# A change to a kernel

A Trainium2 kernel in raw Bass. Each change is traced through the code before it is run; then its result is given, and at the end why.

## The inputs

The reference program's inputs, by name, type and shape:

~~~text
x: float32 [8, 128, 512]
ctx_4096: float32 [8, 128, 512]
mask_BxSxS2_bk0: bool [8, 128, 128]
L0_attn_Wqkv: float32 [512, 384]
L0_attn_bqkv: float32 [384]
L0_attn_Wo: float32 [128, 512]
L0_attn_bo: float32 [512]
L0_xattn_position_bias: float32 [32, 128, 128]
L0_xattn_ln_weight: float32 [512]
L0_xattn_w_q: float32 [4096, 512]
L0_xattn_w_k: float32 [4096, 512]
L0_xattn_w_v: float32 [4096, 512]
L0_xattn_w_out: float32 [512, 4096]
L0_ffn_base_W: float32 [512, 512]
L0_ffn_router_W: float32 [8, 512]
L0_ffn_lora_A: float32 [8, 512, 16]
L0_ffn_lora_B: float32 [8, 16, 512]
~~~

## The kernel

This version passes the check below. Parts that the changes do not touch are left out, as marked.

~~~python
from contextlib import ExitStack
import concourse.bass as bass
from concourse import mybir
ALU = mybir.AluOpType
ACT = mybir.ActivationFunctionType
AX = mybir.AxisListType
F32 = mybir.dt.float32
F32R = mybir.dt.float32r
P = 128
B = 8
C = 512
KC = C // P
T = B * P
HEADS = 32
PAIR = 2
GROUPS = HEADS // PAIR
HALF = B // 2
BANK = 512
QUAD = 32
FFN_PARTS = 4
# ... lines 21 to 23 left out
QKV_COLS, OUT_COLS = slice(0, KC * 3 * P), slice(KC * 3 * P, KC * 3 * P + C)
# ... lines 25 to 28 left out
SLOTS = 7
A11_AT, S_C, S_D, A_LAST = slice(0, 1), slice(1, 3), slice(3, 5), slice(5, 7)
PIECE = PAIR * C
QKA, WV, WO, QKB = range(4)
Q_COLS, K_COLS = slice(0, C), slice(C, 2 * C)
LOOPED = 2 * (GROUPS - 2)
V1, V0, K0, Q0, K1 = range(LOOPED, LOOPED + 5)
FIRST = K1
# ... lines 37 to 40 left out
def decoder_kernel(nc, x, ctx_t, mask, w_qkv, b_qkv, w_o, b_o, ln_w, pos_bias, weights, w_base, w_routed, w_lora_b,
                   out):
    with ExitStack() as ctx:
# ... lines 44 to 48 left out
        def put(name, at, shape, dt=F32):
            return nc.alloc_sbuf_tensor_at(name, shape, dt, offset=at)
        def sb(name, shape, dt=F32):
# ... lines 52 to 54 left out
            return put(name, region(n), shape, dt)
        def sem(name):
            return ctx.enter_context(nc.semaphore(name))
        KB = 1024
        acc = sb("acc", [P, B, C])
        ctx_at, x_at = region(56 * KB), region(56 * KB)
        w_at, raw_at, st_at, rows_at, turn_at = (region(k * KB) for k in (28, 8, 16, 16, 8))
        tok_shape = [P, SLOTS, 2, BANK]
        tok_raw, tok = [], []
        for name, at in (("ctx", ctx_at), ("x", x_at)):
            tok.append([put(f"{name}_hi", at, tok_shape, F32R), put(f"{name}_lo", at + 28 * KB, tok_shape, F32R)])
            tok_raw.append(put(f"{name}_raw", at + 28 * KB, tok_shape))
        OF_CTX, OF_X = 0, 1
        w_shape = [P, SLOTS, 2 * P]
        w = [[put(f"w{p}_hi", w_at + 14 * KB * p, w_shape, F32R),
              put(f"w{p}_lo", w_at + 14 * KB * p + 7 * KB, w_shape, F32R)] for p in range(2)]
        w_sum = [put(f"w{p}_sum", w_at + 14 * KB * p + 7 * KB, w_shape) for p in range(2)]
        raw = [put(f"raw{p}", raw_at + 4 * KB * p, [P, 4, 2 * P]) for p in range(2)]
        last_raw = [t[:, :, :].rearrange("p (i j) n -> p i j n", i=PAIR)[:, :, 1, :] for t in raw]
        st = [put(f"st{p}", st_at + 8 * KB * p, [P, PAIR, 2, BANK]) for p in range(2)]
        turned = put("turned", turn_at, [P, PAIR, B, 4, QUAD])
        rows = put("rows", rows_at, [P, B, C])
        xt = [put("xt_hi", x_at, [P, KC, T], F32R), put("xt_lo", x_at + 16 * KB, [P, KC, T], F32R)]
        wq = [put("wq_hi", x_at + 32 * KB, [P, KC * 3 * P + C], F32R),
              put("wq_lo", x_at + 40 * KB, [P, KC * 3 * P + C], F32R)]
        ot0 = [put("ot0_hi", x_at + 48 * KB, [P, T], F32R), put("ot0_lo", x_at + 52 * KB, [P, T], F32R)]
        raw_a = put("raw_a", turn_at, [P, KC * 3 * P + C])
        qt0, kt0, vt0 = (put(n, rows_at + 4 * KB * i, [P, T]) for i, n in enumerate(("qt0", "kt0", "vt0")))
        probs0 = put("probs0", rows_at + 12 * KB, [P, B, P])
        probs0_t = put("probs0_t", turn_at + 2 * KB, [P, B, P])
        b_o_rows = put("b_o_rows", rows_at, [P, C])
        bias_mask = [put(f"bias_mask{j}", rows_at + 4 * KB * j, [P, B, P]) for j in range(PAIR)]
        mask_add = put("mask_add", rows_at + 8 * KB, [P, B, P])
        bias = put("bias", rows_at + 12 * KB, [P, PAIR, P])
        mask_raw = put("mask_raw", rows_at + 14 * KB, [P, B, P], mask.dtype)
# ... lines 90 to 95 stand in the diff
        by_block = [t[:, :, :].rearrange("p b n -> p (b n)").rearrange("p (c b q) -> p c b q", c=4, b=B)
                    for t in probs]
        weighed = [put("weighed0", w_at + 26 * KB, [P, HALF, P]), put("weighed1", rows_at + 14 * KB, [P, HALF, P])]
        ot = [put("ot_hi", ctx_at + 12 * KB, [P, PAIR, T], F32R), put("ot_lo", ctx_at + 20 * KB, [P, PAIR, T], F32R)]
        ffn_cols = KC * C + KC * ROUTED + C
        ffn = [put("ffn_hi", ctx_at + 28 * KB, [P, ffn_cols], F32R),
               put("ffn_lo", ctx_at + 42 * KB, [P, ffn_cols], F32R)]
        ffn_raw = put("ffn_raw", ctx_at + 42 * KB, [P, ffn_cols])
# ... lines 104 to 108 left out
        earlier = sb("earlier", [P, NE, NE])
# ... lines 110 to 132 left out
        base_s = [t[:, 0:KC * C].rearrange("p (c n) -> p c n", c=KC) for t in ffn]
        routed_s = [t[:, KC * C:KC * (C + ROUTED)].rearrange("p (c n) -> p c n", c=KC) for t in ffn]
        lora_b_s = [t[:, KC * (C + ROUTED):ffn_cols] for t in ffn]
        keys = nc.dram_tensor("keys", [GROUPS, P, PAIR * T], F32).ap()
        values = nc.dram_tensor("values", [GROUPS, QUAD, PAIR * B, 4, 4, QUAD], F32).ap()
        by_blocks = nc.dram_tensor("by_blocks", [PAIR, 4, QUAD, 4, B * QUAD], F32).ap()
        bank = [ctx.enter_context(nc.psum_tensor(f"bank{i}", [P, BANK], F32)) for i in range(8)]
        QK, SC, TO, VO = bank[0:2], bank[2:4], bank[4:6], bank[6:8]
# ... lines 141 to 143 left out
        LAST_OUT = (SC + QK + VO) + SC
# ... lines 145 to 147 left out
        raw_o_loaded = sem("raw_o_loaded")
        small_loaded = sem("small_loaded")
        b_o_loaded = sem("b_o_loaded")
        ctx_loaded = [sem(f"ctx_loaded{s}") for s in range(4)]
        raw_loaded = [sem(f"raw_loaded{p}") for p in range(2)]
        mask_loaded = sem("mask_loaded")
        bias_loaded = sem("bias_loaded")
# ... lines 155 to 161 stand in the diff
        stored = sem("stored")
        ident_ready = sem("ident_ready")
        const_step = sem("const_step")
        consts_ready = sem("consts_ready")
        stats_step = sem("stats_step")
        spread_step = sem("spread_step")
        spread_ready = sem("spread_ready")
# ... lines 169 to 196 left out
        product_done = sem("product_done")
# ... lines 198 to 203 left out
        wo_hi_ready = sem("wo_hi_ready")
        wo_lo_ready = sem("wo_lo_ready")
        scores_done = sem("scores_done")
# ... lines 207 to 212 left out
        probs_turned = sem("probs_turned")
        blocks_turned = sem("blocks_turned")
        probs_t0_copied = sem("probs_t0_copied")
        probs_t1_copied = sem("probs_t1_copied")
        pv_done = sem("pv_done")
        ot_hi_ready = sem("ot_hi_ready")
        ot_lo_ready = sem("ot_lo_ready")
        out_done = sem("out_done")
        out_added = sem("out_added")
# ... lines 222 to 237 left out
        def cols(i, n=P):
            return slice(n * i, n * (i + 1))
# ... lines 240 to 243 left out
        def _(sp):
# ... lines 245 to 249 left out
            def fetch_heads(p, g, part):
                for i in range(PAIR):
                    sp.dma_start(raw[p][:, 2 * i:2 * i + 2, :].rearrange("p j n -> p (j n)"),
                                 weights[g, (QKA, QKB)[i], :, part]).then_inc(raw_loaded[p], 16)
# ... lines 254 to 258 left out
            def fetch_out(g):
                for i in range(PAIR):
                    sp.dma_start(raw_o[:, cols(i, C)], weights[g, WO, :, cols(i, C)]).then_inc(raw_loaded[1], 16)
            def fetch_ctx(n, slot, k, j):
                sp.dma_start(tok_raw[OF_CTX][:, slot, :, :],
                             ctx_t[:, 2 * k:2 * k + 2, cols(j, BANK)]).then_inc(ctx_loaded[n], 16)
# ... lines 265 to 273 left out
            sp.wait_ge(scores_done, 2)
            sp.dma_start(b_o_rows[:, :], b_o.partition_broadcast(P)).then_inc(b_o_loaded, 16)
            def store_keys(k):
                sp.wait_ge(dve_took, 6 * k + 3)
                sp.wait_ge(act_took, 8 * k + 4)
                sp.dma_start(keys[k + 2], st[0][:, :, :, :].rearrange("p i j n -> p (i j n)")).then_inc(k_stored, 16)
# ... lines 280 to 285 left out
            def ahead(k, first=False):
                if not first:
# ... lines 288 to 294 left out
            ahead(0, first=True)
# ... lines 296 to 302 left out
            with sp.Fori(7, GROUPS - 4) as k:
# ... lines 304 to 313 left out
            store_values(GROUPS - 3, GROUPS - 1)
            sp.wait_ge(w_lo_ready[1], 2 * V0 + 2)
            fetch_heads(1, 0, Q_COLS)
            store_values(GROUPS - 2, 1)
            sp.wait_ge(w_lo_ready[0], 2 * K0 + 4)
            fetch_heads(0, 1, K_COLS)
# ... lines 320 to 327 stand in the diff
                                 values[g, :, :, a, :, :].rearrange("q b d n -> q b (d n)")).then_inc(v_loaded, 16)
            def fetch_bias(g):
                sp.wait_ge(bias_mask_ready, PAIR * g)
                sp.dma_start(bias[:, :, :], pos_bias[g]).then_inc(bias_loaded, 16)
            def store_blocks(g, j):
                sp.wait_ge(blocks_turned, 2 * (PAIR * g + j) + 2)
                sp.dma_start(by_blocks[j].rearrange("a k c n -> (a k) (c n)"),
                             by_block[j].rearrange("p c b q -> p (c b q)")).then_inc(blocks_stored[j], 16)
            def load_probs_t(g, j):
                sp.wait_ge(blocks_stored[j], 16 * g + 16)
                if not isinstance(g, int) or g:
                    sp.wait_ge(pv_done, 2 * PAIR * g + 2 * j)
                for c in range(4):
                    sp.dma_start(probs_t[j][cols(c, QUAD), :, :, :].rearrange("k a b q -> k a (b q)"),
                                 by_blocks[j, :, :, c, :].rearrange("a k n -> k a n")
                                 ).then_inc(probs_t_loaded[j], 16)
            def fetch_queries(g):
                sp.wait_ge(w_lo_ready[0], 4 * (Q_USE + g))
                fetch_heads(0, g, Q_COLS)
# ... lines 347 to 355 stand in the diff
            sp.wait_ge(w_lo_ready[0], 2 * K1 + 4)
            fetch_heads(0, 1, Q_COLS)
            store_blocks(0, 0)
# ... lines 359 to 366 stand in the diff
            def fetch_ffn():
                n = 0
                for src, width in ((w_base, KC * C), (w_routed, KC * ROUTED), (w_lora_b, C)):
# ... lines 370 to 384 stand in the diff
                if first:
                    fetch_ffn()
            refill(1, first=True)
            with sp.Fori(2, GROUPS - 2) as g:
                refill(g)
            refill(GROUPS - 2, ahead=1)
# ... lines 391 to 397 left out
        def _(pool):
# ... lines 399 to 428 left out
            def sum_weights(p, m, free=None, between=None):
                if free is not None:
                    pool.wait_ge(product_done, free[0])
# ... lines 432 to 439 left out
                if free is not None:
                    pool.wait_ge(product_done, free[1])
# ... lines 442 to 444 left out
            def sum_for(n):
                sum_weights(n % 2, n // 2, (SLOTS * (n - 1),) * 2)
            def sum_for_queries(g, between=None):
                done = SLOTS * (FIRST + g - 1)
                sum_weights(0, Q_USE + g, (done + 3, done + 5), between)
            def add_mask(g, j):
                pool.wait_ge(bias_loaded, 16 * (g + 1))
                if not isinstance(g, int) or g:
                    pool.wait_ge(scores_biased, 2 * (PAIR * g + j))
# ... lines 454 to 463 stand in the diff
            root(0, half(1), spans(0, 1))
            sum_weights(0, 0)
            pool.wait_ge(w_o_hi_ready, 1)
            pool.tensor_tensor(wq[1][:, OUT_COLS], raw_a[:, OUT_COLS], wq[0][:, OUT_COLS].bitcast(F32),
                               ALU.subtract).then_inc(w_o_lo_ready, 1)
            sum_weights(1, 0)
# ... lines 470 to 479 left out
            with pool.Fori(11, GROUPS - 2) as k:
                sum_weights(0, k, (SLOTS * (2 * k - 1),) * 2)
                sum_weights(1, k, (SLOTS * 2 * k,) * 2)
            for n in (V1, V0, K0, Q0, K1):
                sum_for(n)
            def normalise_probs(g, j, last=False):
                for i in range(2):
                    pool.wait_ge(scale_ready, 2 * (PAIR * g + j) + i + 1)
                    s = PAIR * g + j
                    if last and j:
                        pool.wait_ge(probs_turned, 2 + i + 1)
                    elif not isinstance(s, int) or s:
                        pool.wait_ge(blocks_turned, 2 * s - 1 + i)
                    pool.tensor_tensor(weighed[i][:, :, :], probs[j][:, half(i), :],
                                       row_scale[:, j, half(i)].unsqueeze(2).to_broadcast([P, HALF, P]),
# ... lines 495 to 502 stand in the diff
                at = cols(i, ffn_cols // FFN_PARTS)
                pool.tensor_tensor(ffn[1][:, at], ffn_raw[:, at], ffn[0][:, at].bitcast(F32),
                                   ALU.subtract).then_inc(ffn_lo_ready, 1)
            def pair(g, then=None, last=False):
                if not last:
                    sum_for_queries(g + 1)
# ... lines 509 to 522 stand in the diff
            root(2, half(1), spans(2, 1))
        @block.tensor
        def _(pe):
            def three_pass(out_ap, pairs, start=True, stop=True, again=False):
                n = len(pairs) * 3
                k = 0
                for lhs, rhs in pairs:
                    for a, b in ((0, 0), (0, 1), (1, 0)):
                        ins = pe.matmul(out_ap, lhs[a], rhs[b], start=start and k == 0, stop=stop and k == n - 1,
                                        skip_group_check=again)
                        k += 1
                return ins
            def turn_rows(layer, i):
                if i == 0 and layer:
                    pe.wait_ge(out_added, (0, B, B * (GROUPS + 1) - HALF)[layer])
# ... lines 538 to 558 left out
            def follow_rows(out_ap, lhs, i):
                for c in range(KC):
                    pe.wait_ge(xt_lo_ready, KC * i + c + 1)
                    ins = three_pass(out_ap, [(lhs(c), [s[:, c, cols(i, BANK)] for s in xt])],
                                     start=(c == 0), stop=(c == KC - 1))
                return ins
            def project_qkv(i, parts=(0, 1, 2)):
                for part in parts:
                    n = 3 * i + part
                    if n >= 2:
                        pe.wait_ge(qkv_copied, n - 1)
                    follow_rows(QK[n % 2][:, :], lambda c: [s[:, c, cols(part)] for s in w_qkv_s],
# ... lines 571 to 576 left out
            def scores(i, q, k):
                for t in range(HALF):
                    ins = pe.matmul(SC[i][:, cols(t)], q(HALF * i + t), k(HALF * i + t), start=True, stop=True)
                ins.then_inc(scores_done, 1)
            def own_scores(i):
                scores(i, lambda b: qt0[:, cols(b)], lambda b: kt0[:, cols(b)])
            def turn_probs(s, of, halves=(0, 1)):
                for i in halves:
# ... lines 585 to 588 left out
            def weigh_values(s, values_of, turned_probs, halves=(0, 1)):
                for i in halves:
                    pe.wait_ge((probs_t0_copied, probs_t1_copied)[i], s + 1)
# ... lines 592 to 598 left out
            def own_out(i):
                pe.wait_ge(ot_lo_ready, i + 1)
                pe.wait_ge(w_o_lo_ready, 1)
                for b in range(HALF * i, HALF * (i + 1)):
                    if i:
                        pe.wait_ge(out_added, b - HALF + 1)
                    elif b == len(SC):
                        pe.wait_ge(values_copied, 2)
                    three_pass(OWN_OUT[b][:, :], [([s[:, cols(b)] for s in ot0], w_o_s)]).then_inc(out_done, 1)
            def project(n, p, m, of, slots=range(SLOTS), odd=False, same=False, follow=None):
                y, other = (QK[1], QK[0]) if odd else (QK[0], QK[1])
                for s in slots:
# ... lines 611 to 624 left out
                    to = (y, other, y, other, y, other, y)[s]
                    three_pass(to[:, :],
                               [([h[:, s, cols(k)] for h in w[p]], [h[:, s, k, :] for h in tok[of]])
                                for k in range(2)], start=s in (0, 1, 5), again=True).then_inc(product_done, 1)
            def project_ctx(n, slots=range(SLOTS), **kw):
                project(n, n % 2, n // 2, OF_CTX, slots, odd=n % 2 == 1, **kw)
            def head_scores(g, j):
                s = PAIR * g + j + 1
                if j == 0 and (not isinstance(g, int) or g):
                    pe.wait_ge(out_added, B * g - 2)
# ... lines 635 to 641 stand in the diff
                    pe.wait_ge(probs_t_loaded[j], 64 * g + 64)
# ... lines 643 to 649 stand in the diff
                        b = HALF * i + t
                        ins = pe.matmul(TO[i][:, cols(t)], v[:, j, b, :], probs_t[j][:, :, b, :], start=True, stop=True)
                    ins.then_inc(pv_done, 1)
            def turn_last_probs(j):
                for i in range(2):
                    pe.wait_ge(probs_ready, 2 * (HEADS - 1 + j) + i + 1)
                    for t in range(HALF):
                        ins = pe.transpose(QK[i][:, cols(t)], weighed[i][:, t, :], ident[:, :])
                    ins.then_inc(probs_turned, 1)
            def project_out(g, some=range(B)):
                pe.wait_ge(wo_lo_ready, g + 1)
                for b in some:
                    if b == 0:
                        pe.wait_ge(ot_lo_ready, 2 + 2 * PAIR * g + 3)
                        pe.wait_ge(out_added, B * (g + 1))
                    elif b == 2:
                        pe.wait_ge(ot_lo_ready, 2 + 2 * PAIR * g + 4)
                    elif b == 4:
                        pe.wait_ge(scores_biased, 2 + 2 * PAIR * (g + 2))
                    elif b >= 6:
                        pe.wait_ge(out_added, B * (g + 1) + b - 5)
                    three_pass(OUT[b][:, :],
                               [([s[:, j, cols(b)] for s in ot], [s[:, j, :] for s in wo])
                                for j in range(PAIR)]).then_inc(out_done, 1)
# ... lines 674 to 706 left out
            with pe.Fori(7, GROUPS - 2) as k:
# ... lines 708 to 711 left out
            def project_queries(g, slots):
                project(FIRST + g, 0, Q_USE + g, OF_X, slots, same=True)
            pe.wait_ge(x_lo_ready, SLOTS)
# ... lines 715 to 718 left out
            project_ctx(K1, (0, 1))
            head_scores(0, 1)
            project_ctx(K1, range(2, SLOTS))
            def pair(g, first=False, last=False):
                project_queries(g, range(4))
                weigh_head_values(g - 1, 0)
# ... lines 725 to 733 stand in the diff
                    project_out(g - 1, range(6))
                    turn_last_probs(0)
                    project_out(g - 1, (6, 7))
                else:
                    project_out(g - 1)
            pair(1, first=True)
            with pe.Fori(2, GROUPS - 1) as g:
                pair(g)
            pair(GROUPS - 1, last=True)
# ... lines 743 to 749 stand in the diff
                pe.wait_ge(wo_lo_ready, GROUPS)
                pe.wait_ge(out_added, B * g + 6)
                pe.wait_ge(scores_biased, 2 * HEADS + 2)
                pe.wait_ge(ot_lo_ready, 2 * HEADS)
                part(0, 0)
                part(1, 0)
# ... lines 756 to 770 stand in the diff
                for pair_of in range(2):
                    for c in range(KC):
                        if pair_of == 0:
                            pe.wait_ge(xt_lo_ready, 2 * KC + KC * i + c + 1)
                        for n in range(2):
                            ins = three_pass(VO[n][:, slice(ROUTED_AT * pair_of, ROUTED_AT * pair_of + ROUTED)],
# ... lines 777 to 779 left out
            def base_out(i, some):
                for t in some:
# ... lines 782 to 786 left out
                    three_pass(BASE[t][:, :],
# ... lines 788 to 794 left out
            def lora(i):
                pe.wait_ge(mid_lo_ready, i + 1)
                for t in range(HALF):
                    b = HALF * i + t
                    three_pass(BASE[t][:, :], [([s[:, 0, cols(b)] for s in ot], lora_b_s)],
                               start=False).then_inc(ffn_done, 1)
            turn_rows(2, 0)
            pe.wait_ge(ffn_lo_ready, FFN_PARTS)
            pe.wait_ge(out_added, B * (GROUPS + 1))
# ... lines 804 to 815 left out
        def _(act):
            def split_rows(layer, i):
                for c in range(KC):
                    act.wait_ge(rows_t_done, 2 * KC * layer + KC * i + c + 1)
                    act.activation(xt[0][:, c, cols(i, BANK)], ROWS_T[layer][c][:, :], ACT.Copy,
# ... lines 821 to 827 left out
            def normalise(layer, i, some, last=True):
# ... lines 829 to 832 left out
                if last:
# ... lines 834 to 841 left out
            def copy_probs_t(s, to):
                act.wait_ge(probs_turned, 2 * s + 1)
                act.copy(to[:, half(0), :], tiles(TO[0])).then_inc(probs_t0_copied, 1)
            def split_out(s, to, halves=(0, 1)):
                for i in halves:
                    act.wait_ge(pv_done, 2 * s + i + 1)
                    act.copy(to(i), TO[i][:, :]).then_inc(ot_hi_ready, 1)
            def split_head_out(g, j):
                split_out(PAIR * g + j + 1, lambda i: ot[0][:, j, cols(i, BANK)])
            def copy_qkv(i, part):
                act.wait_ge(qkv_done, 3 * i + part + 1)
                act.activation((qt0, kt0, vt0)[part][:, cols(i, BANK)], QK[(3 * i + part) % 2][:, :], ACT.Identity,
                               bias=b_qkv_cols[:, part:part + 1]).then_inc(qkv_copied, 1)
            def ctx_high(slot):
# ... lines 856 to 860 left out
                act.copy(tok[OF_CTX][0][:, slot, :, :], tok_raw[OF_CTX][:, slot, :, :]).then_inc(ctx_hi_ready, 1)
            def x_high(slot):
# ... lines 863 to 866 left out
                act.copy(tok[OF_X][0][:, slot, :, :], tok_raw[OF_X][:, slot, :, :]).then_inc(x_hi_ready, 1)
            def high(p, m, part, free=None):
                if free is not None:
                    act.wait_ge(product_done, free)
                if part in (0, 3):
                    act.wait_ge(raw_loaded[p], 32 * (m + 1))
                else:
                    act.wait_ge(w_made[p], 4 * m + 2 * part)
                at = (A11_AT, S_C, S_D, A_LAST)[part]
                of = (raw[p][:, 0:1, :], w_sum[p][:, S_C, :], w_sum[p][:, S_D, :], last_raw[p])[part]
                act.copy(w[p][0][:, at, :], of).then_inc(w_hi_ready[p], 1)
            def take(n, which, to, odd=False):
                y, other = (QK[1], QK[0]) if odd else (QK[0], QK[1])
                slot = (0, 1, 2, 6)[which]
                act.wait_ge(product_done, SLOTS * n + slot + 1)
                i, j = ((0, 0), (1, 1), (0, 1), (1, 0))[which]
                act.copy(to[:, i, j, :], (y, other, y, y)[which][:, :]).then_inc(act_took, 1)
            act.wait_ge(raw_qkv_loaded, 16)
            act.copy(wq[0][:, QKV_COLS], raw_a[:, QKV_COLS]).then_inc(w_qkv_hi_ready, 1)
            split_rows(0, 0)
            act.wait_ge(raw_o_loaded, 16)
            act.copy(wq[0][:, OUT_COLS], raw_a[:, OUT_COLS]).then_inc(w_o_hi_ready, 1)
# ... lines 889 to 916 left out
            split_out(0, lambda i: ot0[0][:, cols(i, BANK)], (0,))
# ... lines 918 to 921 left out
            high(0, 1, 0, SLOTS)
            take(1, 1, st[1], odd=True)
            split_out(0, lambda i: ot0[0][:, cols(i, BANK)], (1,))
# ... lines 925 to 929 left out
            def take_first(n, k, of, then=None):
                odd, p = of == 1, 1 - of
                high(p, k, 0, SLOTS * n)
# ... lines 933 to 957 left out
            with act.Fori(9, GROUPS - 2) as k:
                keys_taken(k)
                values_taken(k)
            def take_last(n, of, odd=False, prepare=True):
                p, m = (n + 1) % 2, (n + 1) // 2
                for which in range(4):
                    if prepare:
                        high(p, m, which, SLOTS * n)
                    take(n, which, st[of], odd)
            act.wait_ge(k_stored, 16 * (GROUPS - 2))
            take_last(V1, 0)
            act.wait_ge(v_turned, 4 * (GROUPS - 2))
            take_last(V0, 1, odd=True)
            act.wait_ge(v_turned, 4 * (GROUPS - 1))
# ... lines 972 to 980 stand in the diff
            exponentials(1, 0, probs[0], 0)
            act.wait_ge(scores_done, 6)
            take(K1, 0, kt)
            take(K1, 1, kt)
            exponentials(1, 0, probs[0], 1)
            take(K1, 2, kt)
            high_for_queries(1, (0, 1))
            exponentials(2, 1, probs[1], 0)
            take(K1, 3, kt)
            high_for_queries(1, (2, 3))
            exponentials(2, 1, probs[1], 1)
            def pair(g, then=None, first=False, last=False):
                n = FIRST + g
                act.wait_ge(scores_done, 2 * PAIR * g + 2)
                take(n, 0, qt)
                take(n, 1, qt)
                take(n, 2, qt)
                if first:
                    high_out(0)
                split_head_out(g - 1, 0)
                take(n, 3, qt)
                if not last:
                    high_for_queries(g + 1, (0,))
                split_head_out(g - 1, 1)
                for i in range(2):
                    exponentials(PAIR * g + 1, 0, probs[0], i)
                if not last:
                    high_for_queries(g + 1, (1,))
                for i in range(2):
                    exponentials(PAIR * g + 2, 1, probs[1], i)
# ... lines 1011 to 1019 stand in the diff
                act.wait_ge(ffn_loaded, 48)
                at = cols(i, ffn_cols // FFN_PARTS)
                act.copy(ffn[0][:, at], ffn_raw[:, at]).then_inc(ffn_hi_ready, 1)
            def copy_last_probs(j):
# ... lines 1024 to 1032 stand in the diff
            copy_last_probs(1)
            split_head_out(GROUPS - 1, 1)
            normalise(2, 0, (0, 1))
            def split_last_rows(i):
                for c in range(KC):
                    act.wait_ge(rows_t_done, 4 * KC + KC * i + c + 1)
                    act.activation(xt[0][:, c, cols(i, BANK)], ROWS_T[2][c][:, :], ACT.Copy,
# ... lines 1040 to 1043 left out
            for i in range(2):
# ... lines 1045 to 1047 left out
                act.copy(ot[0][:, 0, cols(i, BANK)], TO[i][:, :]).then_inc(mid_hi_ready, 1)
        @block.vector
        def _(dve):
            def add_out(n, b, banks=None):
                dve.wait_ge(out_done, B * n + b + 1)
                of = (banks or OUT)[b]
                dve.tensor_tensor(acc[:, b, :], of[:, :], acc[:, b, :], ALU.add).then_inc(out_added, 1)
            def row_stats(layer, b):
                if layer == 0:
                    dve.wait_ge(x_loaded[b], 16)
                else:
                    dve.wait_ge(out_added, (0, 0, B * GROUPS)[layer] + b + 1)
# ... lines 1060 to 1096 left out
            def split_rows(layer, i, chunks=range(KC)):
                of_layer = {0: 0, 2: 1}[layer]
                for c in chunks:
                    dve.wait_ge(xt_hi_ready, 2 * KC * of_layer + KC * i + c + 1)
                    of, hi = ROWS_T[layer][c][:, :], xt[0][:, c, cols(i, BANK)].bitcast(F32)
                    dve.tensor_tensor(xt[1][:, c, cols(i, BANK)], of, hi, ALU.subtract).then_inc(xt_lo_ready, 1)
            def own_scores(i):
                dve.wait_ge(scores_done, i + 1)
                dve.tensor_scalar(probs0[:, half(i), :], tiles(SC[i]), SCORE_SCALE, None,
                                  ALU.mult).then_inc(scores_biased, 1)
            def take_scores(g, j, i):
                s = PAIR * g + j + 1
                dve.wait_ge(scores_done, 2 * s + i + 1)
# ... lines 1110 to 1126 left out
            def row_scales(g, j, i):
                s = PAIR * g + j + 1
                dve.wait_ge(exp_done, 2 * s + i + 1)
                dve.reciprocal(inv[:, j, half(i)], sums[:, j, half(i)]).then_inc(inv_ready, 1)
                dve.wait_ge(inv_ready, 2 * s + i + 1)
                dve.tensor_tensor(row_scale[:, j, half(i)], inv[:, j, half(i)], has_key[:, half(i)],
                                  ALU.mult).then_inc(scale_ready, 1)
            def copy_probs_t(s, to):
                dve.wait_ge(probs_turned, 2 * s + 2)
                dve.tensor_copy(to[:, half(1), :], tiles(TO[1])).then_inc(probs_t1_copied, 1)
# ... lines 1137 to 1141 left out
            def copy_last_probs(j):
                dve.wait_ge(probs_turned, 2 + 2 * j + 2)
                dve.tensor_copy(probs_t[j][:, :, half(1), :].rearrange("p a b q -> p b a q"),
                                QK[1][:, :].rearrange("p (b a q) -> p b a q", b=HALF, a=4)).then_inc(probs_t1_copied, 1)
            def split_out(s, hi, lo, halves=(0, 1)):
                for i in halves:
                    dve.wait_ge(ot_hi_ready, 2 * s + i + 1)
# ... lines 1149 to 1156 stand in the diff
                dve.wait_ge(w_hi_ready[p], 4 * m + part + 1)
                if part == 1:
                    dve.wait_ge(w_made[p], 4 * m + 3)
                dve.tensor_tensor(w[p][1][:, at, :], of, w[p][0][:, at, :].bitcast(F32),
                                  ALU.subtract).then_inc(w_lo_ready[p], 1)
            def take(n, which, to, odd=False):
                y, other = (QK[1], QK[0]) if odd else (QK[0], QK[1])
                dve.wait_ge(product_done, SLOTS * n + which + 4)
                dve.wait_ge(act_took, 4 * n + (3, 2, 1)[which])
                i, j = ((0, 1), (1, 1), (0, 0))[which]
                dve.tensor_tensor(to[:, i, j, :], (other, y, other)[which][:, :], to[:, i, j, :],
                                  ALU.add).then_inc(dve_took, 1)
            def ctx_sum(i):
# ... lines 1170 to 1175 left out
                to, a, b = ((1, 6, 0), (2, 3, 1), (4, 3, 6), (6, 5, 2))[i]
                dve.tensor_tensor(t[:, to, :, :], t[:, a, :, :], t[:, b, :, :], ALU.subtract).then_inc(ctx_made, 1)
# ... lines 1178 to 1202 left out
            def copy_values(i):
                dve.wait_ge(values_turned, i + 1)
                dve.tensor_copy(vt0[:, cols(i, BANK)], VO[i][:, :]).then_inc(values_copied, 1)
# ... lines 1206 to 1228 left out
            for part in range(4):
                low(1, 0, part)
# ... lines 1231 to 1238 left out
            for part in range(4):
                low(0, 1, part)
# ... lines 1241 to 1255 left out
            def lows(p, m):
                for part in range(4):
                    low(p, m, part)
# ... lines 1259 to 1276 left out
            def x_sum(*which):
                t = tok_raw[OF_X]
                dve.wait_ge(x_rows_copied, 2 * KC)
                for i in which:
                    if i in (1, 3):
                        dve.wait_ge(x_made, i)
                    to, a, b = ((1, 6, 0), (2, 3, 1), (4, 3, 6), (6, 5, 2))[i]
                    dve.tensor_tensor(t[:, to, :, :], t[:, a, :, :], t[:, b, :, :], ALU.subtract).then_inc(x_made, 1)
# ... lines 1285 to 1311 left out
            with dve.Fori(11, GROUPS - 2) as k:
# ... lines 1313 to 1325 left out
            def low_for_queries(g, part):
                low(0, Q_USE + g, part)
            for j in range(PAIR):
                dve.wait_ge(product_done, SLOTS * K1 + j + 1)
                for i in range(2):
                    take_scores(0, j, i)
                for i in range(2):
                    maxima(j + 1, j, probs[j], i)
# ... lines 1334 to 1356 stand in the diff
                take(n, 2, qt)
                for i in range(2):
                    take_scores(g, 0, i)
                for i in range(2):
                    maxima(PAIR * g + 1, 0, probs[0], i)
# ... lines 1362 to 1370 stand in the diff
                if not last:
                    turn_probs(g, 0, 0)
                    turn_probs(g, 0, 1)
                add_out(g, 2)
                if not last:
                    low_for_queries(g + 1, 0)
                add_out(g, 3)
                row_scales(g, 1, 0)
                row_scales(g, 1, 1)
                add_out(g, 4)
                if not last:
                    low_for_queries(g + 1, 1)
                add_out(g, 5)
                if last:
                    copy_last_probs(0)
# ... lines 1386 to 1400 stand in the diff
                    ins = dve.tensor_scalar(rows[:, b, :], acc[:, b, :], mean_var[:, b, 0:1], rstd[:, 0, b:b + 1],
                                            ALU.subtract, ALU.mult)
                ins.then_inc(rows_ready_v, 1)
            for b in range(HALF):
# ... lines 1405 to 1410 stand in the diff
            add_out(GROUPS, 5, LAST_OUT)
            normalise_last(0)
            add_out(GROUPS, 6, LAST_OUT)
            add_out(GROUPS, 7, LAST_OUT)
            row_stats(2, 4)
            split_rows(2, 0)
# ... lines 1417 to 1462 left out
            def split_mid(i):
                dve.wait_ge(mid_hi_ready, i + 1)
                dve.tensor_tensor(ot[1][:, 0, cols(i, BANK)], TO[i][:, :], ot[0][:, 0, cols(i, BANK)].bitcast(F32),
# ... lines 1466 to 1478 left out
def kernel(x, ctx_4096, mask_BxSxS2_bk0, L0_attn_Wqkv, L0_attn_bqkv, L0_attn_Wo, L0_attn_bo,
# ... lines 1480 to 1493 left out
    pieces[:, WO] = np.asarray(L0_xattn_w_out).T.reshape(GROUPS, PAIR, P, C).transpose(0, 2, 1, 3).reshape(
        GROUPS, P, PIECE)
    routed = np.zeros((C, ROUTED), f)
    routed[:, 0:NE * NR] = np.asarray(L0_ffn_lora_A).transpose(1, 0, 2).reshape(C, NE * NR)
    routed[:, NE * NR:NE * NR + NE] = np.asarray(L0_ffn_router_W).T
    arrays = {
        "x": np.asarray(x).transpose(1, 0, 2),
        "ctx_t": np.asarray(ctx_4096).reshape(T, KC, P).transpose(2, 1, 0),
        "mask": np.asarray(mask_BxSxS2_bk0).transpose(1, 0, 2),
        "w_qkv": chunked(L0_attn_Wqkv),
        "b_qkv": np.asarray(L0_attn_bqkv).reshape(3, P).T,
        "w_o": np.asarray(L0_attn_Wo),
        "b_o": np.asarray(L0_attn_bo),
        "ln_w": np.asarray(L0_xattn_ln_weight).reshape(KC, P).T,
        "pos_bias": np.asarray(L0_xattn_position_bias).reshape(GROUPS, PAIR, P, P).transpose(0, 2, 1, 3),
        "weights": pieces,
        "w_base": chunked(np.asarray(L0_ffn_base_W).T),
        "w_routed": chunked(routed),
        "w_lora_b": np.asarray(L0_ffn_lora_B).reshape(NE * NR, C),
# ... lines 1513 to 1519 left out
    args.append(nc.dram_tensor("out_rows", (P, B, C), F32, kind="ExternalOutput").ap())
# ... lines 1521 to 1523 left out
~~~

## The check

Each version is built for the chip and then run in the instruction-level simulator with its race detector on. The run must end, and the outputs must be finite and agree with the reference within bounds. A version can fail by a data race, a semaphore race, a deadlock, NaN or inf, wrong values, a read of memory that it has not written, or a refusal by the build. The simulator fills memory that was never written with NaN and refuses most reads of bytes that still belong to an earlier tile.

## Change 1, to the kernel above

~~~diff
--- before.py
+++ after.py
@@ -90,6 +90,7 @@
         kt, qt = st
         v = put("v", turn_at, [P, PAIR, B, P])
         wo = [put("wo_hi", w_at + 14 * KB, [P, PAIR, C], F32R), put("wo_lo", w_at + 18 * KB, [P, PAIR, C], F32R)]
+        wo_last = [put("wo_last_hi", w_at, [P, PAIR, C], F32R), put("wo_last_lo", w_at + 4 * KB, [P, PAIR, C], F32R)]
         raw_o = raw[1][:, :, :].rearrange("p a n -> p (a n)")
         probs = [put(f"probs{j + 1}", ctx_at + 4 * KB * j, [P, B, P]) for j in range(PAIR)]
         probs_t = [put("probs_t1", ctx_at + 8 * KB, [P, 4, B, QUAD]), put("probs_t2", w_at + 22 * KB, [P, 4, B, QUAD])]
@@ -155,7 +156,7 @@
         ffn_loaded = sem("ffn_loaded")
         k_stored = sem("k_stored")
         v_stored = sem("v_stored")
-        k_loaded = sem("k_loaded")
+        k_loaded = [sem(f"k_loaded{j}") for j in range(PAIR)]
         v_loaded = sem("v_loaded")
         blocks_stored = [sem(f"blocks_stored{j}") for j in range(PAIR)]
         probs_t_loaded = [sem(f"probs_t_loaded{j}") for j in range(PAIR)]
@@ -320,8 +321,10 @@
             store_values(GROUPS - 1, 0)
             sp.wait_ge(w_lo_ready[1], 2 * Q0 + 2)
             fetch_out(0)
-            def load_keys(g):
-                sp.dma_start(kt[:, :, :, :].rearrange("p i j n -> p (i j n)"), keys[g]).then_inc(k_loaded, 16)
+            def load_keys(g, j):
+                sp.wait_ge(scores_done, 2 * PAIR * (g - 1) + 2 * j + 4)
+                sp.dma_start(kt[:, j, :, :].rearrange("p j n -> p (j n)"),
+                             keys[g, :, cols(j, T)]).then_inc(k_loaded[j], 16)
             def load_values(g):
                 for a in range(4):
                     sp.dma_start(v[cols(a, QUAD), :, :, :].rearrange("q i b n -> q (i b) n"),
@@ -347,9 +350,6 @@
             def next_out(g):
                 sp.wait_ge(wo_lo_ready, g)
                 fetch_out(g)
-            def next_keys(g):
-                sp.wait_ge(scores_done, 2 * PAIR * g + 2)
-                load_keys(g)
             fetch_bias(1)
             sp.wait_ge(v_stored, 64 * GROUPS)
             load_values(0)
@@ -359,8 +359,8 @@
             sp.wait_ge(product_done, SLOTS * (K1 + 1))
             load_probs_t(0, 0)
             store_blocks(0, 1)
+            load_probs_t(0, 1)
             fetch_queries(2)
-            load_probs_t(0, 1)
             next_out(1)
             fetch_bias(2)
             sp.wait_ge(k_stored, 16 * (GROUPS - 2))
@@ -370,15 +370,16 @@
                     sp.dma_start(ffn_raw[:, n:n + width], src).then_inc(ffn_loaded, 16)
                     n += width
             def refill(g, first=False, ahead=2):
+                load_keys(g + 1, 0)
                 sp.wait_ge(pv_done, 2 * PAIR * g + 2)
                 load_values(g)
+                load_keys(g + 1, 1)
                 store_blocks(g, 0)
                 load_probs_t(g, 0)
-                next_keys(g + 1)
                 store_blocks(g, 1)
+                load_probs_t(g, 1)
                 if ahead == 2:
                     fetch_queries(g + 2)
-                load_probs_t(g, 1)
                 next_out(g + 1)
                 if ahead == 2:
                     fetch_bias(g + 2)
@@ -454,10 +455,10 @@
                 pool.tensor_tensor(bias_mask[j][:, :, :], mask_add[:, :, :],
                                    bias[:, j, :].unsqueeze(1).to_broadcast([P, B, P]),
                                    ALU.add).then_inc(bias_mask_ready, 1)
-            def low_out(g):
+            def low_out(g, to=wo):
                 pool.wait_ge(wo_hi_ready, g + 1)
-                pool.tensor_tensor(wo[1][:, :, :].rearrange("p j n -> p (j n)"), raw_o,
-                                   wo[0][:, :, :].rearrange("p j n -> p (j n)").bitcast(F32),
+                pool.tensor_tensor(to[1][:, :, :].rearrange("p j n -> p (j n)"), raw_o,
+                                   to[0][:, :, :].rearrange("p j n -> p (j n)").bitcast(F32),
                                    ALU.subtract).then_inc(wo_lo_ready, 1)
             root(0, slice(0, 2), 1)
             root(0, slice(2, HALF), 2)
@@ -495,8 +496,8 @@
                                        ALU.mult).then_inc(probs_ready, 1)
             add_mask(1, 0)
             sum_for_queries(1, lambda: normalise_probs(0, 0))
+            normalise_probs(0, 1)
             add_mask(1, 1)
-            normalise_probs(0, 1)
             low_out(0)
             def low_ffn(i):
                 pool.wait_ge(ffn_hi_ready, i + 1)
@@ -509,14 +510,16 @@
                 if then is not None:
                     then()
                 normalise_probs(g, 0, last)
+                if last:
+                    low_out(g, wo_last)
                 normalise_probs(g, 1, last)
-                low_out(g)
                 if not last:
+                    low_out(g)
                     add_mask(g + 1, 0)
                     add_mask(g + 1, 1)
-            for g in range(1, 2 + FFN_PARTS):
-                pair(g, (lambda: low_ffn(g - 2)) if g > 1 else None)
-            with pool.Fori(2 + FFN_PARTS, GROUPS - 1) as g:
+            for g in range(1, 3 + FFN_PARTS):
+                pair(g, (lambda: low_ffn(g - 3)) if g > 2 else None)
+            with pool.Fori(3 + FFN_PARTS, GROUPS - 1) as g:
                 pair(g)
             pair(GROUPS - 1, last=True)
             root(2, half(0), spans(2, 0))
@@ -635,7 +638,7 @@
                 for i in range(2):
                     pe.wait_ge(scores_biased, 2 * s - 2 + i + 1)
                     scores(i, lambda b: qt[:, j, b // HALF, cols(b % HALF)], lambda b: kt[:, j, b // HALF, cols(b % HALF)])
-            def weigh_head_values(g, j, last=False):
+            def weigh_head_values(g, j, halves=(0, 1), last=False):
                 s = PAIR * g + j + 1
                 pe.wait_ge(v_loaded, 64 * g + 64)
                 if not last:
@@ -643,7 +646,7 @@
                 pe.wait_ge(ot_lo_ready, 2 * s)
                 if j == 0:
                     pe.wait_ge(out_added, B * g + HALF)
-                for i in range(2):
+                for i in halves:
                     if last:
                         pe.wait_ge((probs_t0_copied, probs_t1_copied)[i], 1 + j + 1)
                     for t in range(HALF):
@@ -725,9 +728,11 @@
                 project_queries(g, range(4, SLOTS))
                 pe.wait_ge(dve_took, 3 * (FIRST + g) + 3)
                 if not first:
-                    pe.wait_ge(k_loaded, 16 * (g - 1))
+                    pe.wait_ge(k_loaded[0], 16 * (g - 1))
                 head_scores(g, 0)
                 weigh_head_values(g - 1, 1)
+                if not first:
+                    pe.wait_ge(k_loaded[1], 16 * (g - 1))
                 pe.wait_ge(act_took, 4 * (FIRST + g) + 4)
                 head_scores(g, 1)
                 if last:
@@ -743,7 +748,7 @@
             def last_out():
                 g = GROUPS - 1
                 def part(b, j):
-                    return three_pass(LAST_OUT[b][:, :], [([s[:, j, cols(b)] for s in ot], [s[:, j, :] for s in wo])],
+                    return three_pass(LAST_OUT[b][:, :], [([s[:, j, cols(b)] for s in ot], [s[:, j, :] for s in wo_last])],
                                       start=(j == 0), stop=(j == 1))
                 weigh_head_values(g, 0, last=True)
                 turn_last_probs(1)
@@ -756,15 +761,19 @@
                 pe.wait_ge(out_added, B * GROUPS)
                 part(4, 0)
                 part(5, 0)
-                weigh_head_values(g, 1, last=True)
+                weigh_head_values(g, 1, (0,), last=True)
                 part(2, 0)
+                pe.wait_ge(probs_t1_copied, 1 + PAIR)
                 part(3, 0)
-                for b in range(B):
-                    if b % HALF == 0:
-                        pe.wait_ge(ot_lo_ready, 2 * HEADS + 1 + b // HALF)
-                    if b >= 6:
-                        pe.wait_ge(out_added, B * GROUPS + b - 6 + 1)
-                        part(b, 0)
+                pe.wait_ge(ot_lo_ready, 2 * HEADS + 1)
+                for b in range(HALF):
+                    part(b, 1).then_inc(out_done, 1)
+                weigh_head_values(g, 1, (1,), last=True)
+                for b in (6, 7):
+                    pe.wait_ge(out_added, B * GROUPS + b - 6 + 1)
+                    part(b, 0)
+                pe.wait_ge(ot_lo_ready, 2 * HEADS + 2)
+                for b in range(HALF, B):
                     part(b, 1).then_inc(out_done, 1)
             last_out()
             def routed(i):
@@ -972,9 +981,9 @@
             take_last(K0, 0)
             act.wait_ge(v_turned, 4 * GROUPS)
             take_last(Q0, 1, odd=True)
-            def high_out(g):
+            def high_out(g, to=wo):
                 act.wait_ge(raw_loaded[1], 32 * (GROUPS + g + 1))
-                act.copy(wo[0][:, :, :].rearrange("p j n -> p (j n)"), raw_o).then_inc(wo_hi_ready, 1)
+                act.copy(to[0][:, :, :].rearrange("p j n -> p (j n)"), raw_o).then_inc(wo_hi_ready, 1)
             def high_for_queries(g, parts):
                 for part in parts:
                     high(0, Q_USE + g, part, SLOTS * (FIRST + g - 1) + (1, 3, 5, 7)[part])
@@ -1011,9 +1020,12 @@
                 if not last:
                     high_for_queries(g + 1, (2, 3))
                 if last:
+                    act.wait_ge(product_done, SLOTS * (FIRST + GROUPS))
+                    high_out(g, wo_last)
                     copy_last_probs(0)
-                act.wait_ge(out_done, B * (g + 1))
-                high_out(g)
+                else:
+                    act.wait_ge(out_done, B * (g + 1))
+                    high_out(g)
                 if then is not None:
                     then()
             def high_ffn(i):
@@ -1024,9 +1036,10 @@
                 act.wait_ge(probs_turned, 2 + 2 * j + 1)
                 act.copy(probs_t[j][:, :, half(0), :].rearrange("p a b q -> p b a q"),
                          QK[0][:, :].rearrange("p (b a q) -> p b a q", b=HALF, a=4)).then_inc(probs_t0_copied, 1)
-            for g in range(1, 1 + FFN_PARTS):
-                pair(g, lambda: high_ffn(g - 1), first=g == 1)
-            with act.Fori(1 + FFN_PARTS, GROUPS - 1) as g:
+            pair(1, first=True)
+            for g in range(2, 2 + FFN_PARTS):
+                pair(g, lambda: high_ffn(g - 2))
+            with act.Fori(2 + FFN_PARTS, GROUPS - 1) as g:
                 pair(g)
             pair(GROUPS - 1, last=True)
             split_head_out(GROUPS - 1, 0)
@@ -1149,8 +1162,9 @@
                     dve.tensor_tensor(lo(i), TO[i][:, :], hi(i).bitcast(F32), ALU.subtract).then_inc(ot_lo_ready, 1)
             def split_own_out(i):
                 split_out(0, lambda i: ot0[0][:, cols(i, BANK)], lambda i: ot0[1][:, cols(i, BANK)], (i,))
-            def split_head_out(g, j):
-                split_out(PAIR * g + j + 1, lambda i: ot[0][:, j, cols(i, BANK)], lambda i: ot[1][:, j, cols(i, BANK)])
+            def split_head_out(g, j, halves=(0, 1)):
+                split_out(PAIR * g + j + 1, lambda i: ot[0][:, j, cols(i, BANK)], lambda i: ot[1][:, j, cols(i, BANK)],
+                          halves)
             def low(p, m, part):
                 at = (A11_AT, S_C, S_D, A_LAST)[part]
                 of = (raw[p][:, 0:1, :], w_sum[p][:, S_C, :], w_sum[p][:, S_D, :], last_raw[p])[part]
@@ -1334,23 +1348,20 @@
             row_scales(0, 0, 0)
             row_scales(0, 0, 1)
             take(K1, 0, kt)
+            low_for_queries(1, 0)
             take(K1, 1, kt)
             turn_probs(0, 0, 0)
             turn_probs(0, 0, 1)
             take(K1, 2, kt)
-            low_for_queries(1, 0)
             low_for_queries(1, 1)
             row_scales(0, 1, 0)
-            row_scales(0, 1, 1)
             low_for_queries(1, 2)
             low_for_queries(1, 3)
+            row_scales(0, 1, 1)
             turn_probs(0, 1, 0)
             turn_probs(0, 1, 1)
-            def pair(g, first=False, last=False):
+            def pair(g, last=False):
                 n = FIRST + g
-                if not first:
-                    low_for_queries(g, 2)
-                    low_for_queries(g, 3)
                 take(n, 0, qt)
                 split_head_out(g - 1, 0)
                 take(n, 1, qt)
@@ -1362,9 +1373,9 @@
                 split_head_out(g - 1, 1)
                 for i in range(2):
                     take_scores(g, 1, i)
+                row_scales(g, 0, 0)
                 for i in range(2):
                     maxima(PAIR * g + 2, 1, probs[1], i)
-                row_scales(g, 0, 0)
                 row_scales(g, 0, 1)
                 add_out(g, 0)
                 add_out(g, 1)
@@ -1386,15 +1397,16 @@
                 else:
                     turn_probs(g, 1, 0)
                     turn_probs(g, 1, 1)
+                    low_for_queries(g + 1, 2)
+                    low_for_queries(g + 1, 3)
                 add_out(g, 6)
                 add_out(g, 7)
-            pair(1, first=True)
-            with dve.Fori(2, GROUPS - 1) as g:
+            with dve.Fori(1, GROUPS - 1) as g:
                 pair(g)
             pair(GROUPS - 1, last=True)
             split_head_out(GROUPS - 1, 0)
             copy_last_probs(1)
-            split_head_out(GROUPS - 1, 1)
+            split_head_out(GROUPS - 1, 1, (0,))
             def normalise_last(i):
                 dve.wait_ge(rstd_ready, spans(2, i))
                 for b in range(HALF * i + HALF // 2, HALF * (i + 1)):
@@ -1405,6 +1417,8 @@
                 add_out(GROUPS, b, LAST_OUT)
                 if b:
                     row_stats(2, b - 1)
+                if b == 2:
+                    split_head_out(GROUPS - 1, 1, (1,))
             row_stats(2, HALF - 1)
             spreads(2, half(0))
             add_out(GROUPS, 4, LAST_OUT)
~~~

### Trace

1. The diff, in order.
- `wo_last`: new names over w_at+0..4 KiB (hi) and +4..8 KiB (lo).
- `k_loaded` becomes two semaphores. `load_keys(g, j)` loads half of `kt` with its own `scores_done` wait; `next_keys` goes.
- SP: `load_probs_t(·,1)` before `fetch_queries`; key loads split inside `refill`.
- Pool: `low_out(g, to)`; `normalise_probs(0,1)` before `add_mask(1,1)`; last `low_out` earlier; `low_ffn` one group later.
- PE: `halves` argument, two `k_loaded` waits, `last_out` reordered onto `wo_last`.
- ACT: `high_out(g, to)`, last one earlier; `high_ffn` one group later.
- DVE: `halves` in `split_head_out`, lows and `row_scales` moved, last half split moved to b == 2.

2. Who else owns the bytes of `wo_last`? `w0_hi` is w_at+0..7 KiB, and `w0_lo` with `w0_sum` is +7..14 KiB. [P, 2, 512] fp32 is 4 KiB, so hi lies in `w0_hi`, and lo covers the rest of `w0_hi` plus 1 KiB of `w0_lo`. ACT first does `act.wait_ge(product_done, SLOTS * (FIRST + GROUPS))` = 7·(32+16) = 336. The last projection is n = 32+15 = 47, ending at 7·48 = 336, so PE has finished with w[0]; its sums, highs and lows preceded those products. Pool's lo write waits `wo_hi_ready` 16, which follows that wait. No later `sum_for_queries` exists, since the last pair skips it. The old `wo` is left for `project_out(14)`, so dropping the `out_done` wait is sound.

3. Is the raw data for `wo_last` present? `raw_loaded[1]` must reach 32·(16+15+1) = 1024: fifteen `fetch_values` calls, one `fetch_heads` call and sixteen `fetch_out` calls at 32 each. `next_out(15)` in `refill(14)` waits `wo_lo_ready` 15, given by `low_out(14)`, which waits for ACT's `high_out(14)` after `out_done` 120, the end of `project_out(13)`. Nothing there needs pair 15.

4. Keys. `scores_done` holds 2 after own scores and 4g+2j+4 after `head_scores(g, j)`. `load_keys(g, j)` waits 4(g-1)+2j+4, exactly the last reader of that half.
- g=2: 8 and 10, after `head_scores(1,0)` and `(1,1)`.
- g=8: 32 and 34.
- g=15: 60 and 62.

PE waits 16(g-1) on each semaphore: 16 at g=2 and 224 at g=15, and loads 2..15 are fourteen. `kt[:, j]` flattens to 1024 columns, matching `cols(j, T)`. The DRAM keys are covered by the remaining `k_stored` wait of 16·14.

5. Can SP now block itself in `refill(g)`? It holds for `head_scores(g,0)`, then `pv_done` 4g+2 (`weigh_head_values(g-1,1)`), then `head_scores(g,1)`. That last one needs `k_loaded[1]` from `refill(g-1)`, `take_scores(g,0)` on DVE, and the bias from `refill(g-2)`. `weigh_head_values(g-1,1)` needs `load_probs_t(g-1,1)`, also in `refill(g-1)`. For g=1 these come from the code before the refills. All its needs are issued earlier on SP.

6. Does `load_probs_t(g,1)` before `fetch_queries(g+2)` close a cycle? It needs `turn_probs(g,1)`, which follows `low_for_queries(g+1,1)`. Those weights come from `fetch_queries(g+1)`, one refill earlier. `fetch_queries(g+2)` then waits for all four lows of g+1, now at the end of DVE's pair g. ACT produces highs 2 and 3 of g+1 after its second exponentials and before waiting on `out_done`. No cycle.

7. The DVE prologue. `low_for_queries(1, 0)` stands before `take(K1, 1)`. Does ACT's `high_for_queries(1,(0,1))` need that take? ACT comes to it after `take(K1,2)` and the first exponentials, which use maxima already done. Part 0 needs product 7·32+1 and raw data fetched by `fetch_heads(0, 1, Q_COLS)`, which SP issues ahead of `store_blocks(0,0)`. `row_scales(0,1,1)` after lows 2 and 3 also waits on nothing later: ACT does highs (2,3), then the second exponentials. Pool's `normalise_probs(0,1)` waits on scales and `blocks_turned`, neither of which needs `add_mask(1,1)`.

8. Loop bounds. DVE pairs run 1..14, then 15; lows 2,3 of g=15 fall in pair 14 and those of g=1 in the prologue, so none is lost. `high_ffn` runs 0..3 after ACT pairs 2..5; `low_ffn` 0..3 in Pool pairs 3..6; the loops resume at 6 and 7. `low_ffn(0)` waits `ffn_hi_ready` 1, produced after ACT pair 2. In the loop, `row_scales(g,0,0)` before `maxima` needs only the exponentials of head 2g+1, whose maxima precede it, and the inv count stays in order.

9. Pool at the end. `low_out(15, wo_last)` sits between the two normalisations. ACT's high precedes `copy_last_probs(0)`, while `normalise_probs(15,1)` waits `probs_turned` from `turn_last_probs(0)`, which needs only the first normalisation and `project_out(14, range(6))`. It is clear.

10. `last_out`, with LAST_OUT = SC, QK, VO, SC. `weigh_head_values(15,1,(0,))` waits `probs_t0_copied` 3, freeing QK[0] for `part(2,0)`. The added wait `1 + PAIR` = 3 on `probs_t1_copied` frees QK[1] for `part(3,0)`. The first half raises `pv_done` to 65; ACT and DVE split it, `ot_lo_ready` becomes 65, and parts (0..3, 1) read only columns of half 0. `out_done` goes to 132.

11. Does the second half meet DVE in a ring? PE then weighs half 1 (`pv_done` 66) without waiting on additions. DVE performs add 0, 1, 2, then the half-1 split, reaching 66. PE's waits for b=6,7 are `out_added` 129 and 130, before that split in DVE order. `part(6,0)` and `part(7,0)` therefore enter SC only after its readers. TO[1] was released by `ot_lo_ready` 64, and TO[0] is another bank, so the Trainium skill's bank-collision rule is respected. Each bank has one open accumulation group.

12. Do `v` or `probs_t` change before the delayed half? Rows at `rows_at` overlap neither: `v` is at `turn_at`, `probs_t2` at w_at+22 KiB. Lines 104-108 and 110-132 are left out, so any further alias there cannot be checked.

13. Each new access has an ordering edge and no wait cycle appears. The riskiest is `wo_last` over w[0], closed by `act.wait_ge(product_done, SLOTS * (FIRST + GROUPS))`; next is the half-by-half ending, closed by the 65 and 66 waits. The forecast is a pass, with the unseen aliases as remaining doubt.

Verdict before the run: it passes the check (chance of passing: 87 in 100).

### Result

The version passed the check. It also gave the right result on a Trainium2 chip.

## Why change 1 passed

A near version failed with a data race:

~~~text
PsumBankConflict: PSUM bank conflict (core 0): PE WRITE(bank1) and the earlier DVE READ(bank1) both use PSUM bank 1, partitions 0-31, and nothing orders them: the earlier instruction is DVE instruction #1030 and engine PE is only synchronized with DVE instructions through #1029.
Prior Instruction I-6060 : DVE TensorCopy wait:S[probs_turned]>=6 out=[dt.float32@probs_t2_94_set+128:[[1024, 128], [32, 4], [256, 4], [1, 32]]] in=[dt.float32@bank1_set:[[512, 128], [1, 512]]]  update:S[probs_t1_copied]++1
[cut]
~~~

From that version to this one:

~~~diff
--- before.py
+++ after.py
@@ -764,4 +764,5 @@
                 weigh_head_values(g, 1, (0,), last=True)
                 part(2, 0)
+                pe.wait_ge(probs_t1_copied, 1 + PAIR)
                 part(3, 0)
                 pe.wait_ge(ot_lo_ready, 2 * HEADS + 1)
~~~

The easiest place to break was the split of the last weighing. `LAST_OUT` makes `part(3, 0)` write `QK[1]`, which is bank1. DVE's `copy_last_probs(1)` reads that bank after `probs_turned` 6 and then raises `probs_t1_copied` to 3 (one for own probabilities, one for each last copy).

In the earlier kernel, `weigh_head_values(g, 1, last=True)` ran both halves before `part(3, 0)`. Its i = 1 trip waited for `probs_t1_copied` 1 + 1 + 1 = 3, so DVE's read was over. With `(0,)` only `probs_t0_copied` is awaited, and the other wait moves behind `part(3, 0)`. The added `pe.wait_ge(probs_t1_copied, 1 + PAIR)` puts the same 3 back in front.

The near version differs only by that line. Its message names PE's write and DVE instruction #1030, I-6060, a TensorCopy of bank1 waiting `probs_turned` >= 6: that copy. PE was synchronized only through #1029.

The rule is the message's: two engines on one PSUM bank and partitions need an order. The Trainium skill's PSUM page agrees, stating that such a collision raises an error on the chip and that colliding reads mostly return wrong data. The near version on a chip: not run.

The trace in hindsight. The forecast was right. Step 10 decided it: it named `QK[1]`, the 3 on `probs_t1_copied` and the write it frees, which is exactly what the near version's message tests. Its other counts hold too: `pv_done` 64 + 1 = 65, and `out_done` 128 + 4 = 132. Step 11's 129 and 130 also recount correctly. Step 12 left aliases in unprinted lines open; the pass shows no harm from them in the simulated run, and the correct chip result agrees for its run.

To carry over. When a loop over halves is split and one half is moved later, list the waits that move with it and check whether an instruction left in between, here `part(3, 0)` writing `QK[1]`, relied on one of them to free its PSUM bank.
